# A change to a kernel

A Trainium2 kernel in raw Bass. Each change is traced through the code before it is run; then its result is given, and at the end why.

## The inputs

The reference program's inputs, by name, type and shape:

~~~text
x: float32 [6250, 128]
src: int32 [100000]
dst: int32 [100000]
edge_attr_128: float32 [100000, 128]
edge_attr_16: float32 [100000, 16]
edge_weight: float32 [100000]
L0_gnn_Wm1: float32 [306, 128]
L0_gnn_bm1: float32 [128]
L0_gnn_Wm2: float32 [128, 128]
L0_gnn_bm2: float32 [128]
L0_gnn_Wm3: float32 [128, 128]
L0_gnn_bm3: float32 [128]
L0_gnn_Wu1: float32 [256, 128]
L0_gnn_bu1: float32 [128]
L0_gnn_Wu2: float32 [128, 128]
L0_gnn_bu2: float32 [128]
L0_gnn_Wi1: float32 [128, 128]
L0_gnn_bi1: float32 [128]
L0_gnn_Wi2: float32 [128, 128]
L0_gnn_bi2: float32 [128]
L1_gnn_att_w: float32 [1, 384]
L1_gnn_att_b: float32 [1]
~~~

## The kernel

This version passes the check below. Parts that the changes do not touch are left out, as marked.

~~~python
N, E, H = 6250, 100000, 128
P = 128
NB = 49
NP = NB * P
ME = 512
M = 196
LASTB = E - ME
MASKED = (M * ME - E) // 4
TR = 6400
K = 4
RAD = 50
GRP = 4
W = 128
TOP = NP - W
NE, NGP, NOD = 6, 3, 6
FORCE = None
def edge0(m):
    return min(m * ME, LASTB)
class Plan:
    SEMS = {}
    def __init__(self, nc, ctx, prefix):
        self.nc, self.ctx, self.prefix = nc, ctx, prefix
        self.queues = {k: [] for k in ("pe", "act", "dve", "pool", "sp")}
        self.counts, self.owner = {}, {}
    def op(self, eng, fn, *waits, inc=None, n=1):
        if inc is not None:
            if inc not in self.counts:
                self.SEMS[self.prefix + inc] = self.ctx.enter_context(self.nc.semaphore(self.prefix + inc))
                self.counts[inc], self.owner[inc] = 0, eng
            assert self.owner[inc] == eng, inc
            self.counts[inc] += n
        self.queues[eng].append((fn, [w for w in waits if w is not None], inc, n))
        return self.at(inc) if inc is not None else None
    def at(self, inc):
        return (self.prefix + inc, self.counts[inc]) if inc in self.counts else None
    def run(self, eng, e, seen):
        for fn, waits, inc, n in self.queues[eng]:
            for name, value in waits:
                if seen.get(name, 0) < value:
                    e.wait_ge(self.SEMS[name], value)
                    seen[name] = value
            ins = fn()
            if inc is not None:
                ins.then_inc(self.SEMS[self.prefix + inc], n)
def gnn_kernel(nc, A, out):
# ... lines 46 to 49 left out
    ALU, ACT, AX = mybir.AluOpType, mybir.ActivationFunctionType, mybir.AxisListType
    V, S, T, G, SP = nc.vector, nc.scalar, nc.tensor, nc.gpsimd, nc.sync
    COEFF = -0.5 / (10.0 / 49.0) ** 2
    ctx = ExitStack()
    with ctx:
        pc = Plan(nc, ctx, "c_")
        op = pc.op
        def sb(name, shape, dt=f32):
            return ctx.enter_context(nc.sbuf_tensor(name, shape, dt))
        def dr(name, shape, dt=f32):
            return nc.dram_tensor(name, shape, dt, kind="Internal").ap()
        class Region:
            def __init__(self, name, size):
                self.t, self.size, self.off = sb(name, [P, size]), size, 0
            def take(self, shape, dt=f32):
                n = 1
                for k in shape:
                    n *= k
                words = n if dt != bf16 else n // 2
                assert self.off + words <= self.size
                v = self.t[:, self.off:self.off + words]
                self.off += words
                if dt != f32:
                    v = v.bitcast(dt)
                if len(shape) == 2:
                    v = v.rearrange("p (a b) -> p a b", a=shape[0])
                if len(shape) == 3:
                    v = v.rearrange("p (a b c) -> p a b c", a=shape[0], b=shape[1])
                return v
        banks = [ctx.enter_context(nc.psum_tensor(f"bank{i}", [P, 512], f32)) for i in range(8)]
# ... lines 80 to 82 left out
        acch, acce = ra.t[:, 0:NP], ra.t[:, NP:2 * NP]
        cst = sb("cst", [P, 264])
        ident, iota = cst[:, 0:128], cst[:, 128:256]
        thr, wcol, dummy, noff = (cst[:, 256 + i:257 + i] for i in range(4))
        identb = sb("identb", [P, P], bf16)
        iotab = sb("iotab", [P, P], bf16)
        onesb = sb("onesb", [P, P], bf16)
        zerob = sb("zerob", [P, 160], bf16)
        lo = {k: sb("lo_" + k, [P, 4, M]) for k in "sd"}
        hi = {k: sb("hi_" + k, [P, 4, M]) for k in "sd"}
# ... lines 93 to 95 left out
        ce = sb("ce", [P, 4, M])
        baser = sb("baser", [1, M + 1], i32)
        wm1a = sb("wm1a", [P, 2, H])
        wc = [sb(f"wc{i}", [P, H]) for i in range(2)]
        wm2 = sb("wm2", [P, H])
# ... lines 101 to 108 left out
        bm2r = sb("bm2r", [P, 4, H], bf16)
        attw = sb("attw", [P, 3, H])
        attb = sb("attb", [P, 1])
# ... lines 112 to 118 left out
        ring = Region("ring", 17000)
        ptab, qtab = dr("ptab", [NP, 3 * H], bf16), dr("qtab", [NP, 3 * H], bf16)
# ... lines 121 to 136 left out
        ring.off = 0
        def load(dst, src, eng="sp", name="ld"):
            e = {"sp": SP, "act": S}[eng]
            return op(eng, lambda: e.dma_start(dst, src), inc=f"{name}_{eng}", n=16)
# ... lines 141 to 174 left out
        wld, cld = pc.at("ld_sp"), pc.at("cst_act")
        def zero_tables(pl, k):
            for i in range(K):
                for j in range(5):
                    v = tabs[k][i].rearrange("(p r) c -> p (r c)", p=P)[:, j * 1280:(j + 1) * 1280]
                    z = pl.op("sp", lambda v=v: SP.dma_start(v, zerof), z0, inc="tz", n=16)
            return z
# ... lines 182 to 292 left out
        tabdone = [pc.at("pt0"), pc.at("pt1")]
# ... lines 294 to 296 left out
        op("pe", lambda: T.matmul(banks[7][:, 0:NB], zerob[:, 0:P], zerob[:, 0:NB], start=True, stop=False,
                                  skip_group_check=True), wready, inc="acc0")
        def tail_norm(pl, state):
            def dv(fn, *w):
                state["dv"] = pl.op("dve", fn, state.get("dv"), *w, inc="nd")
                return state["dv"]
            def ac(fn, *w):
                return pl.op("act", fn, *w, inc="na")
            def rstd(o):
                d = dv(lambda: V.tensor_scalar(o[:, :], mv[:, :, 1], 1e-5, None, ALU.add))
                a = ac(lambda: S.activation(o[:, :], o[:, :], ACT.Sqrt), d)
                return dv(lambda: V.reciprocal(o[:, :], o[:, :]), a)
            return dv, ac, rstd
# ... lines 310 to 334 left out
        def image_scale(dv, ac):
            d = dv(lambda: V.tensor_scalar(nb[1][:, :], nb[1][:, :], 1e-30, None, ALU.max))
            a = ac(lambda: S.activation(nb[2][:, :], nb[1][:, :], ACT.Sqrt), d)
            a = ac(lambda: S.activation(nb[4][:, :], nb[2][:, :], ACT.Tanh), a)
            dv(lambda: V.reciprocal(nb[5][:, :], nb[2][:, :]), a)
            dv(lambda: V.tensor_tensor(nb[5][:, :], nb[5][:, :], nb[4][:, :], ALU.mult))
            dv(lambda: V.tensor_scalar(nb[4][:, :], nb[4][:, :], 1e-15, None, ALU.max))
            dv(lambda: V.reciprocal(nb[4][:, :], nb[4][:, :]))
            dv(lambda: V.tensor_scalar(nb[4][:, :], nb[4][:, :], 0.996, 1.0, ALU.mult, ALU.min))
            dv(lambda: V.tensor_tensor(nb[5][:, :], nb[5][:, :], nb[4][:, :], ALU.mult))
        def radial_load(pl, g, wb, free):
            h = GRP // 2
            for half in range(2):
                for c in range(h):
                    e0 = edge0(g * GRP + half * h + c)
                    t = pl.op("sp", lambda half=half, c=c, e0=e0: SP.dma_start(
                        wb[64 * half:64 * half + 64, c, :],
                        A["edge_weight"][e0:e0 + ME].rearrange("(o e) -> o e", o=1).to_broadcast([64, ME])), free,
                        inc=f"wb{g % 2}", n=16)
            return t
        def radial(pl, wb, rd, loaded, free):
            a = pl.op("act", lambda: S.activation(wb, wb, ACT.Square, bias=noff), loaded, inc="rsq")
            return pl.op("act", lambda: S.activation(rd.rearrange("p c (s e) -> p c e s", s=4),
                                                     wb.rearrange("p c (e s) -> p c e s", s=4), ACT.Exp, scale=COEFF), a, free,
                         inc="rex")
        pf = Plan(nc, ctx, "f_")
        fo = pf.op
        rx.off = rt.off = ra.off = ring.off = 0
        gp = [rx.take([4, 3 * H], bf16) for _ in range(NGP)]
        rad = [rx.take([2, ME]) for _ in range(2)]
        wbc = [rx.take([2, ME]) for _ in range(2)]
        qw = [ring.take([3 * H], bf16) for _ in range(3)]
        ea = [ring.take([4, H]) for _ in range(NE)]
        prod = ring.take([4, H])
        ohd = [ring.take([4, W]) for _ in range(NOD)]
        ohl = [ring.take([4, P], bf16) for _ in range(2)]
        ohh = [ring.take([4, P], bf16) for _ in range(3)]
        ohtd = [ring.take([4, P], bf16) for _ in range(2)]
        ohts = [ring.take([8, P], bf16) for _ in range(2)]
        ohlf = [ring.take([4, P]) for _ in range(2)]
        sel = [ring.take([4, P]) for _ in range(2)]
        idf = ring.take([4])
        idx = [ring.take([4], i32) for _ in range(3)]
        mk = ring.take([4, 52])
        oha = [ring.take([4, NB]) for _ in range(2)]
        lg, at = [ring.take([4]) for _ in range(2)], [ring.take([4]) for _ in range(2)]
        bwin = [ring.take([4], bf16) for _ in range(3)]
        at0 = ring.off
        h1 = [ring.take([ME]) for _ in range(2)]
        val = [ring.take([4, H]) for _ in range(2)]
        ring.off = at0
        nu, nt_, nz, nr = [[ring.take([2, H]) for _ in range(2)] for _ in range(4)]
        assert ring.off == at0 + 2048
        rs = [ring.take([4, H]) for _ in range(3)]
        tch = [ra.t[:, i * 2048:(i + 1) * 2048].rearrange("p (k b f) -> p k b f", k=K, b=4) for i in range(3)]
        sup = xT.rearrange("p (b f) -> p b f", b=NB)
        TN = M + 4
        N5 = TN + 29
        PLAIN = N5 + 17 + 3 - M
        items = [("A", m) for m in range(M)] + [("B", m) for m in range(PLAIN)]
        late = 0
        for m in range(PLAIN, M):
            items.append(("BA", m))
            while late * (M - PLAIN) < PLAIN * (m - PLAIN + 1):
                items.append(("T", late))
                late += 1
        k = {}
        free = {}
        def base(e, m):
            return e.value_load(baser[0:1, m:m + 1], min_val=0, max_val=TOP)
        z = fo("pool", lambda: G.memset(ra.t[:, :], 0.0), tz, b3, *start, inc="zacc")
        for r in range(3):
            fo("dve", lambda r=r: V.memset(ohh[r], 0.0), *start, *tabdone, inc="zh")
            zh = pf.at("zh")
            k["ohh", r - 3] = fo("dve", lambda r=r: V.memset(ohh[r][:, :, NB:NB + 3], 1.0), zh, inc="zh")
        def prefetch(i):
            if i >= len(items) or items[i][0] == "T":
                return
            m = items[i][1]
            e0, v = edge0(m), ea[i % NE]
            k["ea", i] = fo("sp", lambda: SP.dma_start(
                v, A["edge_attr_128"][e0:e0 + ME, :].rearrange("(p s) f -> p s f", s=4)), *tabdone,
                *k.get(("eafree", i - NE), ()), inc=f"ea{i % NE}", n=16)
        def gather(i):
            if i >= len(items) or items[i][0] != "A":
                return
            m, v = items[i][1], gp[i % NGP]
            for s in range(4):
                k["gp", i] = fo("pool", lambda s=s: G.indirect_dma_start(
                    out=v[:, s, :], out_offset=None, in_=ptab[:, :],
                    in_offset=bass.IndirectOffsetOnAxis(ap=gis[:, s, m:m + 1], axis=0)),
                    cols, *tabdone, pc.at("xt"), k.get(("h1p", i - NGP)), inc=f"gp{i % NGP}", n=16)
        def s0(i):
            kind, m = items[i]
            src = "d" if kind == "A" else "s"
            if kind == "A":
                v = ea[i % NE]
                k["dot"] = fo("dve", lambda: V.tensor_tensor(prod, v, attw[:, 2:3, :].to_broadcast([P, 4, H]), ALU.mult),
                              k["ea", i], k.get("ce"), inc="dot")
                k["eafree", i] = [k["dot"]]
                q = qw[i % 3]
                k["qw", i] = fo("sp", lambda: SP.dma_start(q, qtab[bass.ds(base(SP, m), W), :]), *tabdone,
                                k.get(("h1p", i - 3)), inc=f"qw{i % 3}", n=16)
            elif kind in ("BA", "T"):
                q = bwin[i % 3]
                k["bw", i] = fo("sp", lambda: SP.dma_start(q, btab[bass.ds(base(SP, m), W), :]), k["btab"],
                                k.get(("gat", i - 3)), inc=f"bw{i % 3}", n=16)
            o, l, h = ohd[i % NOD], ohl[i % 2], ohh[i % 3]
            for s in range(4):
                k["od", i] = fo("dve", lambda s=s: V.tensor_scalar(o[:, s, :], iota, rel[:, s, m:m + 1], None, ALU.is_equal),
                                k.get(("odfree", i - NOD)), *start, inc="od")
            for s in range(4):
                fo("dve", lambda s=s: V.tensor_scalar(l[:, s, :], iotab[:, :], lo[src][:, s, m:m + 1], None, ALU.is_equal),
                   *k.get(("olfree", i - 2), ()), inc="ol")
            for s in range(4):
                k["oh", i] = fo("dve", lambda s=s: V.tensor_scalar(h[:, s, 0:NB], iotab[:, 0:NB], hi[src][:, s, m:m + 1], None,
                                                                   ALU.is_equal), k.get(("ohh", i - 3)),
                                *k.get(("ohhfree", i - 3), ()), inc="ol")
            if kind == "A":
                k["ce"] = fo("dve", lambda: V.tensor_reduce(ce[:, :, m], prod, AX.X, ALU.add), k["dot"], inc="ce")
        def s1(i):
            kind, m = items[i]
            o, l, h = ohd[i % NOD], ohl[i % 2], ohh[i % 3]
            if kind != "A":
                bk = banks[1][:, :].bitcast(bf16).rearrange("p (a e) -> p a e", a=8)
                n = 4 if kind == "T" else 8
                for s in range(n):
                    w = l[:, s, :] if s < 4 else h[:, s - 4, :]
                    p = fo("pe", lambda s=s, w=w: T.transpose(bk[:, s, :], w, identb[:, :]), k["oh", i], free.get(1), inc="ots")
                ot = ohts[i % 2]
                free[1] = k["ots", i] = fo("act", lambda: S.copy(ot[:, 0:n, :], bk[:, 0:n, :]), p, k.get(("otsfree", i - 2)),
                                           inc="otsc")
            if kind != "B":
                for s in range(4):
                    p2 = fo("pe", lambda s=s: T.transpose(banks[3][:, s * P:(s + 1) * P], o[:, s, :], ident), k["od", i],
                            free.get(3), inc="otd")
                k["odfree", i] = p2
                od = ohtd[i % 2]
                free[3] = k["otd", i] = fo("act", lambda: S.copy(od.rearrange("p s e -> p (s e)"), banks[3][:, :]), p2,
                                           k.get(("otdfree", i - 2)), inc="otdc")
            if kind != "T":
                bank, c0_ = (banks[7], 0) if kind == "A" else (banks[0], 0)
                for s in range(4):
                    p = fo("pe", lambda s=s: T.matmul(bank[:, c0_:c0_ + NB], l[:, s, :], h[:, s, 0:NB], start=False, stop=False,
                                                      skip_group_check=True), k["oh", i], inc="cnt")
            k["olfree", i] = [p]
            k["ohhfree", i] = [p]
            if kind in ("BA", "T"):
                f = ohlf[i % 2]
                k["olf", i] = fo("act", lambda: S.copy(f, l), k["oh", i], k.get(("smm", i - 2)), inc="olf")
                k["olfree", i] = [p, k["olf", i]]
        def s2(i):
            kind, m = items[i]
            if kind == "A":
                g, od, q, hh = gp[i % NGP], ohtd[i % 2], qw[i % 3], h1[i % 2]
                half, c = divmod(m % GRP, GRP // 2)
                rd = rad[(m // GRP) % 2]
                fo("pe", lambda: T.matmul(banks[1][:, :], wc[half][:, :], rd[:, c, :], start=True, stop=False,
                                          skip_group_check=True), k["rad", m // GRP], free.get(1), inc="h1p")
                for u in range(3):
                    k["otdfree", i] = fo("pe", lambda u=u: T.matmul(
                        banks[1][:, :], q[:, u * H:(u + 1) * H], od.rearrange("p s e -> p (s e)"), start=False, stop=False,
                        skip_group_check=True), k["otd", i], k["qw", i], inc="h1p")
                for s in range(4):
                    for u in range(3):
                        p = fo("pe", lambda s=s, u=u: T.matmul(banks[1][:, s * P:(s + 1) * P], g[:, s, u * H:(u + 1) * H],
                                                               identb[:, :], start=False, stop=(u == 2),
                                                               skip_group_check=True), k["gp", i], inc="h1p")
                k["h1p", i] = k["radused", m // GRP] = p
                free[1] = k["h1", i] = fo("act", lambda: S.activation(hh, banks[1][:, :], ACT.Silu), p, k.get(("h2p", i - 2)),
                                          inc="h1")
                return
            ot, od, h = ohts[i % 2], ohtd[i % 2], ohh[i % 3]
            if kind != "T":
                sl = sel[i % 2]
                for s in range(4):
                    for u in range(2):
                        p = fo("pe", lambda s=s, u=u: T.matmul(
                            banks[2][:, s * P:(s + 1) * P], ot[:, 4 * u + s, :], ot[:, 4 * u + s, :],
                            start=(s == 0 and u == 0), stop=(u == 1), skip_group_check=True), k["ots", i], free.get(2),
                            inc="selp")
                k["otsfree", i] = p
                free[2] = k["sel", i] = fo("act", lambda: S.activation(sl.rearrange("p s e -> p (s e)"), banks[2][:, :],
                                                                       ACT.Relu, bias=neg4[:, :]), p, k.get(("rp", i - 2)),
                                           neg4z, inc="sel")
            if kind != "B":
                bw = bwin[i % 3]
                for s in range(4):
                    for u in range(3):
                        fo("pe", lambda s=s, u=u: T.matmul(banks[7][:, s * 52:s * 52 + NB], ot[:, s, :], abp[:, 0, u, :],
                                                           start=(s == 0 and u == 0), stop=(u == 2), skip_group_check=True),
                           k["ots", i], k["abp"], free.get(7), inc="gat")
                for s in range(4):
                    p = fo("pe", lambda s=s: T.matmul(banks[7][:, s * 52 + NB:s * 52 + 52], od[:, s, :], bw[:, 0:3],
                                                      start=False, stop=True, skip_group_check=True), k["otd", i], k["bw", i],
                           inc="gat")
                k["otsfree", i] = k["otdfree", i] = k["gat", i] = p
                lgi, ati, oi = lg[i % 2], at[i % 2], oha[i % 2]
                free[7] = d = fo("dve", lambda: V.tensor_tensor(mk, banks[7][:, 0:208].rearrange("p (s b) -> p s b", s=4),
                                                                h[:, :, 0:52], ALU.mult), p, k.get("mkr"), inc="mk")
                k["mkr"] = d = fo("dve", lambda: V.tensor_reduce(lgi, mk, AX.X, ALU.add), d, k.get(("at", i - 2)), inc="mk")
                d = fo("dve", lambda: V.tensor_tensor(lgi, lgi, ce[:, :, m], ALU.add), d, inc="mk")
                k["at", i] = a = fo("act", lambda: S.activation(ati, lgi, ACT.Sigmoid, bias=attb[:, :]), d,
                                    k.get(("oha", i - 2)), inc="at")
                k["atdve", i] = a
        def s2b(i):
            if items[i][0] not in ("BA", "T"):
                return
            ati, oi, h = at[i % 2], oha[i % 2], ohh[i % 3]
            k["oha", i] = fo("dve", lambda: V.tensor_tensor(
                oi, h[:, :, 0:NB], ati.rearrange("p (s o) -> p s o", o=1).to_broadcast([P, 4, NB]), ALU.mult), k["at", i],
                k.get(("smm", i - 2)), inc="oha")
            k["ohhfree", i] = k.get(("ohhfree", i), []) + [k["oha", i]]
        def s3(i):
            kind, m = items[i]
            if kind == "A":
                hh, v = h1[i % 2], val[i % 2]
                fo("pe", lambda: T.matmul(banks[2][:, :], onesb[:, :], bm2r[:, :, :].rearrange("p s f -> p (s f)"), start=True,
                                          stop=False, skip_group_check=True), free.get(2), inc="h2p")
                for s in range(4):
                    p = fo("pe", lambda s=s: T.matmul(banks[2][:, s * P:(s + 1) * P], hh[:, s * P:(s + 1) * P], wm2[:, :],
                                                      start=False, stop=True, skip_group_check=True), k["h1", i], inc="h2p")
                k["h2p", i] = p
                free[2] = k["h2", i] = fo("act", lambda: S.activation(v.rearrange("p s f -> p (s f)"), banks[2][:, :], ACT.Silu),
                                          p, k.get(("w", i - 2)), inc="h2")
                return
            if kind != "B":
                f, oi = ohlf[i % 2], oha[i % 2]
                for s in range(4):
                    k["smm", i] = k["sdone"] = fo("pe", lambda s=s: T.matmul(
                        banks[0][:, 98:147], f[:, s, :], oi[:, s, :], start=False, stop=False, skip_group_check=True),
                        k["olf", i], k["oha", i], inc="smm")
            if kind == "T":
                return
            v, o, sl, r, ix = ea[i % NE], ohd[i % NOD], sel[i % 2], rs[state["nsc"] % 3], idx[state["nsc"] % 3]
            j = state["nsc"]
            state["nsc"] += 1
            for s in range(4):
                fo("pe", lambda s=s: T.matmul(banks[4][:, 0:W], v[:, s, :], o[:, s, :], start=(s == 0), stop=(s == 3),
                                              skip_group_check=True), k["ea", i], k["od", i], *free.get(4, ()), inc="rp")
            for s in range(4):
                fo("pe", lambda s=s: T.matmul(banks[4][:, 128 + s:129 + s], sl[:, s, :], wcol, start=False, stop=True,
                                              skip_group_check=True), k["sel", i], inc="rp")
            p1 = pf.at("rp")
            for s in range(4):
                p = fo("pe", lambda s=s: T.matmul(banks[5][:, s * P:(s + 1) * P], sl[:, s, :], v[:, s, :], start=(s == 0),
                                                  stop=True, skip_group_check=True), free.get(5), inc="rp")
            k["rp", i] = k["odfree", i] = p
            k["eafree", i] = [p]
            gone = [k.get(("sc", j - 3, s)) for s in range(4)]
            free[5] = a = fo("act", lambda: S.copy(r.rearrange("p s f -> p (s f)"), banks[5][:, :]), p, *gone, k.get("wlast"),
                             inc="rs")
            k["idf"] = d = fo("dve", lambda: V.scalar_tensor_tensor(out=idf, in0=banks[4][:, 128:132], scalar=thr,
                                                                    in1=mds[:, :, m], op0=ALU.is_lt, op1=ALU.mult), p1,
                              k.get("idx"), inc="idf")
            k["idx"] = x = fo("dve", lambda: V.tensor_scalar(ix, idf, dummy, None, ALU.add), d, *gone, inc="idx")
            def add():
                w = acce[:, bass.ds(base(V, m), W)]
                return V.tensor_tensor(w, w, banks[4][:, 0:W], ALU.add)
            k["acce"] = e = fo("dve", add, p1, z, k.get("acce"), inc="acce")
            free[4] = [d, e]
            for s in range(4):
                tb = tabs["s"][s]
                k["sc", j, s] = fo("pool", lambda s=s, tb=tb: G.indirect_dma_start(
                    out=tb[:, :], out_offset=bass.IndirectOffsetOnAxis(ap=ix[:, s:s + 1], axis=0), in_=r[:, s, :],
                    in_offset=None, compute_op=ALU.add), a, x, tz, k.get(("sc", j - 1, s)), inc=f"sc{s}", n=16)
        def s4(i):
            kind, m = items[i]
            if kind != "A":
                return
            v, o = val[i % 2], ohd[i % NOD]
            for s in range(4):
                p = fo("pe", lambda s=s: T.matmul(banks[4][:, 0:W], v[:, s, :], o[:, s, :], start=(s == 0), stop=(s == 3)),
                       k["h2", i], *free.get(4, ()), inc="w")
            k["w", i] = k["wlast"] = k["odfree", i] = p
            def add():
                w = acch[:, bass.ds(base(V, m), W)]
                return V.tensor_tensor(w, w, banks[4][:, 0:W], ALU.add)
            k["acch"] = d = fo("dve", add, p, z, k.get("acch"), inc="acch")
            free[4] = [d]
        pairs = [list(range(2 * j, min(2 * j + 2, NB))) for j in range(25)]
        def n0(j):
            bl = pairs[j]
            for u, b in enumerate(bl):
                fo("pe", lambda u=u, b=b: T.matmul(banks[3][:, u * P:(u + 1) * P], xT[:, b * P:(b + 1) * P], wu1[:, 0, :],
                                                   start=(u == 0), stop=False, skip_group_check=True), free.get(3), k["acch"],
                   inc="n0")
                fo("pe", lambda u=u: T.matmul(banks[3][:, u * P:(u + 1) * P], onesb[:, :], bias3[:, 2, :], start=False,
                                              stop=False, skip_group_check=True), inc="n0")
                p = fo("pe", lambda u=u, b=b: T.matmul(banks[3][:, u * P:(u + 1) * P], acch[:, b * P:(b + 1) * P], w31[:, :],
                                                       start=False, stop=True, skip_group_check=True), inc="n0")
            t = nz[j % 2]
            for u, b in enumerate(bl):
                d = fo("dve", lambda u=u, b=b: V.scalar_tensor_tensor(
                    out=t[:, u, :], in0=vbc[:, :], scalar=acc[:, 1, b:b + 1], in1=banks[3][:, u * P:(u + 1) * P], op0=ALU.mult,
                    op1=ALU.add), p, k["cntd"], k.get(("nu", j - 2)), k["wlast"], inc="nz")
            free[3] = d
            o, n = nu[j % 2], len(bl)
            k["nu", j] = fo("act", lambda: S.activation(o[:, 0:n, :], t[:, 0:n, :], ACT.Silu), d, k.get(("n1", j - 2)),
                            inc="nu")
        def n1(j):
            bl, o, t = pairs[j], nu[j % 2], nt_[j % 2]
            for u in range(len(bl)):
                p = fo("pe", lambda u=u: T.transpose(banks[6][:, u * P:(u + 1) * P], o[:, u, :], ident), k["nu", j],
                       free.get(6), inc="n1")
            k["n1", j] = p
            n = len(bl)
            free[6] = k["nt", j] = fo("dve", lambda: V.tensor_copy(t[:, 0:n, :], banks[6][:, 0:n * P].rearrange(
                "p (u f) -> p u f", u=n)), p, k.get(("n2", j - 2)), inc="nt")
        def n2(j):
            n, t, r = len(pairs[j]), nt_[j % 2], nr[j % 2]
            k["n2", j] = p = fo("pe", lambda: T.matmul(banks[7][:, 0:n * P], w21[:, :], t[:, 0:n, :], start=True, stop=True),
                                k["nt", j], free.get(7), inc="n2")
            free[7] = k["nr", j] = fo("act", lambda: S.activation(r[:, 0:n, :], banks[7][:, 0:n * P].rearrange(
                "p (u f) -> p u f", u=n), ACT.Silu, bias=b21[:, :]), p, k.get(("n3", j - 2)), inc="nr")
# ... lines 650 to 667 left out
        def n5(b):
            d = fdv(lambda: V.tensor_scalar(x_sb[:, b, :], x_sb[:, b, :], mv[:, b, 0:1], nb[0][:, b:b + 1], ALU.subtract,
                                            ALU.mult))
            fdv(lambda: V.tensor_tensor_reduce(out=junk, in0=x_sb[:, b, :], in1=x_sb[:, b, :], scale=1.0, scalar=0.0,
                                               op0=ALU.mult, op1=ALU.add, accum_out=nb[1][:, b:b + 1]))
            for j in range(2):
                fdv(lambda j=j: V.tensor_tensor_reduce(out=junk, in0=x_sb[:, b, :], in1=attw[:, j, :], scale=1.0, scalar=0.0,
                                                       op0=ALU.mult, op1=ALU.add, accum_out=ab[j][:, b:b + 1]))
        def nodes(t):
            if t == TN:
                k["cntd"] = fo("dve", lambda: V.tensor_copy(acc[:, 1, :], banks[7][:, 0:NB]), pf.at("cnt"), inc="cntd")
                free[7] = k["cntd"]
                for b0 in range(0, full, 12):
                    fo("sp", lambda b0=b0: SP.dma_start(x_sb[:, b0:b0 + 12, :], A["x"][b0 * P:(b0 + 12) * P, :].rearrange(
                        "(b p) f -> p b f", p=P)), k["h1p", M - 1], k["rad", M // GRP - 1], inc="x", n=16)
                zz = fo("dve", lambda: V.memset(x_sb[96:128, full, :], 0.0), k["h1p", M - 1], k["rad", M // GRP - 1],
                        inc="cntd")
                k["x"] = fo("sp", lambda: SP.dma_start(x_sb[0:N - full * P, full, :], A["x"][full * P:N, :]), zz, inc="x",
                            n=16)
            for c, f in ((3, n3), (2, n2), (1, n1), (0, n0)):
                if 0 <= t - TN - c < 25:
                    f(t - TN - c)
            if t == N5 - 1:
                frstd(nb[0])
            if N5 <= t < N5 + 17:
                for b in range(3 * (t - N5), min(3 * (t - N5) + 3, NB)):
                    n5(b)
            if t == N5 + 17:
                log_scale(fdv, fac)
                d = k["abp"] = fdv(lambda: V.tensor_copy(bt[:, :, 0:3], abp[:, 1, :, :].rearrange("p k b -> p b k")))
                k["btab"] = fo("sp", lambda: SP.dma_start(btab.rearrange("(b p) c -> p b c", p=P), bt[:, :, :]), d, inc="bt",
                               n=16)
        def radials(t):
            g, r = divmod(t + 6, GRP)
            if r == 0 and 0 <= g < M // GRP:
                k["wb", g] = radial_load(pf, g, wbc[g % 2], k.get(("rad", g - 2)) or pc.at("xt"))
            g, r = divmod(t + 2, GRP)
            if r == 0 and 0 <= g < M // GRP:
                k["rad", g] = radial(pf, wbc[g % 2], rad[g % 2], k["wb", g], k.get(("radused", g - 2)))
        st6, junk = sb("st6", [P, 2, 6]), prod[:, 0, :]
        neg4 = sb("neg4", [P, 1])
        neg4z = fo("dve", lambda: V.memset(neg4[:, :], -4.0), inc="neg4")
        ni = len(items)
        for t in range(-6, ni + 5):
            for c, f in ((4, s4), (3, s3), (2, s2), (1, s1)):
                if 0 <= t - c < ni:
                    f(t - c)
            if 0 <= t < ni:
                s0(t)
            if 0 <= t - 2 < ni:
                s2b(t - 2)
            nodes(t)
            radials(t)
            if t + 2 >= 0:
                prefetch(t + 2)
            if t + 1 >= 0:
                gather(t + 1)
        dv, ac, rstd = fdv, fac, frstd
        state["dv"] = pf.at("acce")
        dv(lambda: V.tensor_copy(acc[:, 0, :], banks[0][:, 0:NB]), pf.at("cnt"), pf.at("smm"), k.get("idx"), k.get("mkr"))
        dv(lambda: V.tensor_scalar(rcnt[:, :, :], acc[:, 0:2, :], 1.0, None, ALU.max))
        dv(lambda: V.reciprocal(rcnt[:, :, :], rcnt[:, :, :]))
        dv(lambda: V.tensor_scalar(acc[:, 2, :], banks[0][:, 98:147], 1.0, None, ALU.add))
        dv(lambda: V.tensor_tensor(nb[3][:, :], nb[3][:, :], acc[:, 2, :], ALU.mult))
        ready = state["dv"]
        sq = None
        sdone = [k["sc", M - 1, s] for s in range(4)]
        for q in range(13):
            n = min(4, NB - 4 * q)
            tc_ = tch[q % 3]
            for i in range(K):
                tt = fo("sp", lambda i=i, q=q, n=n, tc_=tc_: SP.dma_start(
                    tc_[:, i, 0:n, :], tabs["s"][i][4 * q * P:(4 * q + n) * P, :].rearrange("(b p) f -> p b f", p=P)),
                    *sdone, ready, k.get(("tc", q - 3)), inc=f"tc{q % 3}", n=16)
            bk, bd = banks[1 + q % 2], banks[5 + q % 2]
            for u in range(n):
                p2 = fo("pe", lambda u=u, q=q, bd=bd: T.transpose(bd[:, u * P:(u + 1) * P], acce[:, (4 * q + u) * P:
# ... lines 745 to 800 left out
        def body(name, e):
            seen = {}
            pc.run(name, e, seen)
            e.wait_ge(Plan.SEMS[flag[0]], flag[1])
            ok = e.value_load(baser[0:1, M:M + 1], min_val=0, max_val=1)
            with e.If(ok == 1):
                pf.run(name, e, dict(seen))
            with e.Else():
                pg.run(name, e, dict(seen))
        @block.sync
        def _(e):
            body("sp", e)
        @block.gpsimd
        def _(e):
            body("pool", e)
        @block.scalar
        def _(e):
            body("act", e)
        @block.vector
        def _(e):
            body("dve", e)
        @block.tensor
        def _(e):
            body("pe", e)
_INS = ['x', 'src', 'dst', 'edge_attr_128', 'edge_weight', 'L0_gnn_Wm1', 'L0_gnn_bm1', 'L0_gnn_Wm2', 'L0_gnn_bm2',
# ... lines 826 to 840 left out
def kernel(**inputs):
# ... lines 842 to 847 left out
    for name in _INS + ["consts"]:
        a = consts() if name == "consts" else _np.ascontiguousarray(inputs[name])
        arrays[f"in_{name}"] = a
        args[name] = nc.dram_tensor(f"in_{name}", a.shape, _mybir.dt.from_np(a.dtype), kind="ExternalInput").ap()
    out = nc.dram_tensor("out_0", (6250, 128), _mybir.dt.float32, kind="ExternalOutput").ap()
# ... lines 853 to 856 left out
~~~

## The check

Each version is built for the chip and then run in the instruction-level simulator with its race detector on. The run must end, and the outputs must be finite and agree with the reference within bounds. A version can fail by a data race, a semaphore race, a deadlock, NaN or inf, wrong values, a read of memory that it has not written, or a refusal by the build. The simulator fills memory that was never written with NaN and refuses most reads of bytes that still belong to an earlier tile.

## Change 1, to the kernel above

~~~diff
--- before.py
+++ after.py
@@ -12,7 +12,7 @@
 GRP = 4
 W = 128
 TOP = NP - W
-NE, NGP, NOD = 6, 3, 6
+NE, NGP, NOD = 5, 3, 6
 FORCE = None
 def edge0(m):
     return min(m * ME, LASTB)
@@ -352,8 +352,9 @@
                         A["edge_weight"][e0:e0 + ME].rearrange("(o e) -> o e", o=1).to_broadcast([64, ME])), free,
                         inc=f"wb{g % 2}", n=16)
             return t
-        def radial(pl, wb, rd, loaded, free):
-            a = pl.op("act", lambda: S.activation(wb, wb, ACT.Square, bias=noff), loaded, inc="rsq")
+        def radial_square(pl, wb, loaded):
+            return pl.op("act", lambda: S.activation(wb, wb, ACT.Square, bias=noff), loaded, inc="rsq")
+        def radial(pl, wb, rd, a, free):
             return pl.op("act", lambda: S.activation(rd.rearrange("p c (s e) -> p c e s", s=4),
                                                      wb.rearrange("p c (e s) -> p c e s", s=4), ACT.Exp, scale=COEFF), a, free,
                          inc="rex")
@@ -367,9 +368,9 @@
         ea = [ring.take([4, H]) for _ in range(NE)]
         prod = ring.take([4, H])
         ohd = [ring.take([4, W]) for _ in range(NOD)]
-        ohl = [ring.take([4, P], bf16) for _ in range(2)]
-        ohh = [ring.take([4, P], bf16) for _ in range(3)]
-        ohtd = [ring.take([4, P], bf16) for _ in range(2)]
+        ohl = [ring.take([4, P], bf16) for _ in range(4)]
+        ohh = [ring.take([4, P], bf16) for _ in range(4)]
+        ohtd = [ring.take([4, P], bf16) for _ in range(3)]
         ohts = [ring.take([8, P], bf16) for _ in range(2)]
         ohlf = [ring.take([4, P]) for _ in range(2)]
         sel = [ring.take([4, P]) for _ in range(2)]
@@ -388,7 +389,7 @@
         rs = [ring.take([4, H]) for _ in range(3)]
         tch = [ra.t[:, i * 2048:(i + 1) * 2048].rearrange("p (k b f) -> p k b f", k=K, b=4) for i in range(3)]
         sup = xT.rearrange("p (b f) -> p b f", b=NB)
-        TN = M + 4
+        TN = M + 6
         N5 = TN + 29
         PLAIN = N5 + 17 + 3 - M
         items = [("A", m) for m in range(M)] + [("B", m) for m in range(PLAIN)]
@@ -403,10 +404,10 @@
         def base(e, m):
             return e.value_load(baser[0:1, m:m + 1], min_val=0, max_val=TOP)
         z = fo("pool", lambda: G.memset(ra.t[:, :], 0.0), tz, b3, *start, inc="zacc")
-        for r in range(3):
+        for r in range(4):
             fo("dve", lambda r=r: V.memset(ohh[r], 0.0), *start, *tabdone, inc="zh")
             zh = pf.at("zh")
-            k["ohh", r - 3] = fo("dve", lambda r=r: V.memset(ohh[r][:, :, NB:NB + 3], 1.0), zh, inc="zh")
+            k["ohh", r - 4] = fo("dve", lambda r=r: V.memset(ohh[r][:, :, NB:NB + 3], 1.0), zh, inc="zh")
         def prefetch(i):
             if i >= len(items) or items[i][0] == "T":
                 return
@@ -439,22 +440,22 @@
                 q = bwin[i % 3]
                 k["bw", i] = fo("sp", lambda: SP.dma_start(q, btab[bass.ds(base(SP, m), W), :]), k["btab"],
                                 k.get(("gat", i - 3)), inc=f"bw{i % 3}", n=16)
-            o, l, h = ohd[i % NOD], ohl[i % 2], ohh[i % 3]
+            o, l, h = ohd[i % NOD], ohl[i % 4], ohh[i % 4]
+            for s in range(4):
+                fo("dve", lambda s=s: V.tensor_scalar(l[:, s, :], iotab[:, :], lo[src][:, s, m:m + 1], None, ALU.is_equal),
+                   *k.get(("olfree", i - 4), ()), inc="ol")
+            for s in range(4):
+                k["oh", i] = fo("dve", lambda s=s: V.tensor_scalar(h[:, s, 0:NB], iotab[:, 0:NB], hi[src][:, s, m:m + 1], None,
+                                                                   ALU.is_equal), k.get(("ohh", i - 4)),
+                                *k.get(("ohhfree", i - 4), ()), inc="ol")
             for s in range(4):
                 k["od", i] = fo("dve", lambda s=s: V.tensor_scalar(o[:, s, :], iota, rel[:, s, m:m + 1], None, ALU.is_equal),
                                 k.get(("odfree", i - NOD)), *start, inc="od")
-            for s in range(4):
-                fo("dve", lambda s=s: V.tensor_scalar(l[:, s, :], iotab[:, :], lo[src][:, s, m:m + 1], None, ALU.is_equal),
-                   *k.get(("olfree", i - 2), ()), inc="ol")
-            for s in range(4):
-                k["oh", i] = fo("dve", lambda s=s: V.tensor_scalar(h[:, s, 0:NB], iotab[:, 0:NB], hi[src][:, s, m:m + 1], None,
-                                                                   ALU.is_equal), k.get(("ohh", i - 3)),
-                                *k.get(("ohhfree", i - 3), ()), inc="ol")
             if kind == "A":
                 k["ce"] = fo("dve", lambda: V.tensor_reduce(ce[:, :, m], prod, AX.X, ALU.add), k["dot"], inc="ce")
         def s1(i):
             kind, m = items[i]
-            o, l, h = ohd[i % NOD], ohl[i % 2], ohh[i % 3]
+            o, l, h = ohd[i % NOD], ohl[i % 4], ohh[i % 4]
             if kind != "A":
                 bk = banks[1][:, :].bitcast(bf16).rearrange("p (a e) -> p a e", a=8)
                 n = 4 if kind == "T" else 8
@@ -469,9 +470,9 @@
                     p2 = fo("pe", lambda s=s: T.transpose(banks[3][:, s * P:(s + 1) * P], o[:, s, :], ident), k["od", i],
                             free.get(3), inc="otd")
                 k["odfree", i] = p2
-                od = ohtd[i % 2]
+                od = ohtd[i % 3]
                 free[3] = k["otd", i] = fo("act", lambda: S.copy(od.rearrange("p s e -> p (s e)"), banks[3][:, :]), p2,
-                                           k.get(("otdfree", i - 2)), inc="otdc")
+                                           k.get(("otdfree", i - 3)), inc="otdc")
             if kind != "T":
                 bank, c0_ = (banks[7], 0) if kind == "A" else (banks[0], 0)
                 for s in range(4):
@@ -479,32 +480,35 @@
                                                       skip_group_check=True), k["oh", i], inc="cnt")
             k["olfree", i] = [p]
             k["ohhfree", i] = [p]
-            if kind in ("BA", "T"):
-                f = ohlf[i % 2]
+        def s3c(i):
+            if items[i][0] in ("BA", "T"):
+                f, l = ohlf[i % 2], ohl[i % 4]
                 k["olf", i] = fo("act", lambda: S.copy(f, l), k["oh", i], k.get(("smm", i - 2)), inc="olf")
-                k["olfree", i] = [p, k["olf", i]]
+                k["olfree", i] = k["olfree", i] + [k["olf", i]]
         def s2(i):
             kind, m = items[i]
             if kind == "A":
-                g, od, q, hh = gp[i % NGP], ohtd[i % 2], qw[i % 3], h1[i % 2]
+                g, od, q, hh = gp[i % NGP], ohtd[i % 3], qw[i % 3], h1[i % 2]
+                bi = (1, 5)[i % 2]
+                bk = banks[bi]
                 half, c = divmod(m % GRP, GRP // 2)
                 rd = rad[(m // GRP) % 2]
-                fo("pe", lambda: T.matmul(banks[1][:, :], wc[half][:, :], rd[:, c, :], start=True, stop=False,
-                                          skip_group_check=True), k["rad", m // GRP], free.get(1), inc="h1p")
+                fo("pe", lambda: T.matmul(bk[:, :], wc[half][:, :], rd[:, c, :], start=True, stop=False,
+                                          skip_group_check=True), k["rad", m // GRP], free.get(bi), inc="h1p")
                 for u in range(3):
                     k["otdfree", i] = fo("pe", lambda u=u: T.matmul(
-                        banks[1][:, :], q[:, u * H:(u + 1) * H], od.rearrange("p s e -> p (s e)"), start=False, stop=False,
+                        bk[:, :], q[:, u * H:(u + 1) * H], od.rearrange("p s e -> p (s e)"), start=False, stop=False,
                         skip_group_check=True), k["otd", i], k["qw", i], inc="h1p")
                 for s in range(4):
                     for u in range(3):
-                        p = fo("pe", lambda s=s, u=u: T.matmul(banks[1][:, s * P:(s + 1) * P], g[:, s, u * H:(u + 1) * H],
+                        p = fo("pe", lambda s=s, u=u: T.matmul(bk[:, s * P:(s + 1) * P], g[:, s, u * H:(u + 1) * H],
                                                                identb[:, :], start=False, stop=(u == 2),
                                                                skip_group_check=True), k["gp", i], inc="h1p")
                 k["h1p", i] = k["radused", m // GRP] = p
-                free[1] = k["h1", i] = fo("act", lambda: S.activation(hh, banks[1][:, :], ACT.Silu), p, k.get(("h2p", i - 2)),
+                free[bi] = k["h1", i] = fo("act", lambda: S.activation(hh, bk[:, :], ACT.Silu), p, k.get(("h2p", i - 2)),
                                           inc="h1")
                 return
-            ot, od, h = ohts[i % 2], ohtd[i % 2], ohh[i % 3]
+            ot, od, h = ohts[i % 2], ohtd[i % 3], ohh[i % 4]
             if kind != "T":
                 sl = sel[i % 2]
                 for s in range(4):
@@ -529,18 +533,17 @@
                                                       start=False, stop=True, skip_group_check=True), k["otd", i], k["bw", i],
                            inc="gat")
                 k["otsfree", i] = k["otdfree", i] = k["gat", i] = p
-                lgi, ati, oi = lg[i % 2], at[i % 2], oha[i % 2]
+                lgi = lg[i % 2]
                 free[7] = d = fo("dve", lambda: V.tensor_tensor(mk, banks[7][:, 0:208].rearrange("p (s b) -> p s b", s=4),
                                                                 h[:, :, 0:52], ALU.mult), p, k.get("mkr"), inc="mk")
                 k["mkr"] = d = fo("dve", lambda: V.tensor_reduce(lgi, mk, AX.X, ALU.add), d, k.get(("at", i - 2)), inc="mk")
-                d = fo("dve", lambda: V.tensor_tensor(lgi, lgi, ce[:, :, m], ALU.add), d, inc="mk")
-                k["at", i] = a = fo("act", lambda: S.activation(ati, lgi, ACT.Sigmoid, bias=attb[:, :]), d,
-                                    k.get(("oha", i - 2)), inc="at")
-                k["atdve", i] = a
+                k["lg", i] = fo("dve", lambda: V.tensor_tensor(lgi, lgi, ce[:, :, m], ALU.add), d, inc="mk")
         def s2b(i):
             if items[i][0] not in ("BA", "T"):
                 return
-            ati, oi, h = at[i % 2], oha[i % 2], ohh[i % 3]
+            lgi, ati, oi, h = lg[i % 2], at[i % 2], oha[i % 2], ohh[i % 4]
+            k["at", i] = fo("act", lambda: S.activation(ati, lgi, ACT.Sigmoid, bias=attb[:, :]), k["lg", i],
+                            k.get(("oha", i - 2)), inc="at")
             k["oha", i] = fo("dve", lambda: V.tensor_tensor(
                 oi, h[:, :, 0:NB], ati.rearrange("p (s o) -> p s o", o=1).to_broadcast([P, 4, NB]), ALU.mult), k["at", i],
                 k.get(("smm", i - 2)), inc="oha")
@@ -548,22 +551,17 @@
         def s3(i):
             kind, m = items[i]
             if kind == "A":
-                hh, v = h1[i % 2], val[i % 2]
-                fo("pe", lambda: T.matmul(banks[2][:, :], onesb[:, :], bm2r[:, :, :].rearrange("p s f -> p (s f)"), start=True,
-                                          stop=False, skip_group_check=True), free.get(2), inc="h2p")
+                hh, v, bi = h1[i % 2], val[i % 2], (2, 6)[i % 2]
+                bk = banks[bi]
+                fo("pe", lambda: T.matmul(bk[:, :], onesb[:, :], bm2r[:, :, :].rearrange("p s f -> p (s f)"), start=True,
+                                          stop=False, skip_group_check=True), free.get(bi), inc="h2p")
                 for s in range(4):
-                    p = fo("pe", lambda s=s: T.matmul(banks[2][:, s * P:(s + 1) * P], hh[:, s * P:(s + 1) * P], wm2[:, :],
+                    p = fo("pe", lambda s=s: T.matmul(bk[:, s * P:(s + 1) * P], hh[:, s * P:(s + 1) * P], wm2[:, :],
                                                       start=False, stop=True, skip_group_check=True), k["h1", i], inc="h2p")
                 k["h2p", i] = p
-                free[2] = k["h2", i] = fo("act", lambda: S.activation(v.rearrange("p s f -> p (s f)"), banks[2][:, :], ACT.Silu),
+                free[bi] = k["h2", i] = fo("act", lambda: S.activation(v.rearrange("p s f -> p (s f)"), bk[:, :], ACT.Silu),
                                           p, k.get(("w", i - 2)), inc="h2")
                 return
-            if kind != "B":
-                f, oi = ohlf[i % 2], oha[i % 2]
-                for s in range(4):
-                    k["smm", i] = k["sdone"] = fo("pe", lambda s=s: T.matmul(
-                        banks[0][:, 98:147], f[:, s, :], oi[:, s, :], start=False, stop=False, skip_group_check=True),
-                        k["olf", i], k["oha", i], inc="smm")
             if kind == "T":
                 return
             v, o, sl, r, ix = ea[i % NE], ohd[i % NOD], sel[i % 2], rs[state["nsc"] % 3], idx[state["nsc"] % 3]
@@ -582,8 +580,7 @@
             k["rp", i] = k["odfree", i] = p
             k["eafree", i] = [p]
             gone = [k.get(("sc", j - 3, s)) for s in range(4)]
-            free[5] = a = fo("act", lambda: S.copy(r.rearrange("p s f -> p (s f)"), banks[5][:, :]), p, *gone, k.get("wlast"),
-                             inc="rs")
+            free[5] = a = fo("act", lambda: S.copy(r.rearrange("p s f -> p (s f)"), banks[5][:, :]), p, *gone, inc="rs")
             k["idf"] = d = fo("dve", lambda: V.scalar_tensor_tensor(out=idf, in0=banks[4][:, 128:132], scalar=thr,
                                                                     in1=mds[:, :, m], op0=ALU.is_lt, op1=ALU.mult), p1,
                               k.get("idx"), inc="idf")
@@ -607,11 +604,22 @@
                 p = fo("pe", lambda s=s: T.matmul(banks[4][:, 0:W], v[:, s, :], o[:, s, :], start=(s == 0), stop=(s == 3)),
                        k["h2", i], *free.get(4, ()), inc="w")
             k["w", i] = k["wlast"] = k["odfree", i] = p
+        def s4b(i):
+            m = items[i][1]
+            if items[i][0] != "A":
+                return
             def add():
                 w = acch[:, bass.ds(base(V, m), W)]
                 return V.tensor_tensor(w, w, banks[4][:, 0:W], ALU.add)
-            k["acch"] = d = fo("dve", add, p, z, k.get("acch"), inc="acch")
+            k["acch"] = d = fo("dve", add, k["w", i], z, k.get("acch"), inc="acch")
             free[4] = [d]
+        def s4s(i):
+            if items[i][0] in ("BA", "T"):
+                f, oi = ohlf[i % 2], oha[i % 2]
+                for s in range(4):
+                    k["smm", i] = k["sdone"] = fo("pe", lambda s=s: T.matmul(
+                        banks[0][:, 98:147], f[:, s, :], oi[:, s, :], start=False, stop=False, skip_group_check=True),
+                        k["olf", i], k["oha", i], inc="smm")
         pairs = [list(range(2 * j, min(2 * j + 2, NB))) for j in range(25)]
         def n0(j):
             bl = pairs[j]
@@ -703,25 +711,27 @@
                 k["wb", g] = radial_load(pf, g, wbc[g % 2], k.get(("rad", g - 2)) or pc.at("xt"))
             g, r = divmod(t + 2, GRP)
             if r == 0 and 0 <= g < M // GRP:
-                k["rad", g] = radial(pf, wbc[g % 2], rad[g % 2], k["wb", g], k.get(("radused", g - 2)))
+                k["rsq", g] = radial_square(pf, wbc[g % 2], k["wb", g])
+            g, r = divmod(t + 1, GRP)
+            if r == 0 and 0 <= g < M // GRP:
+                k["rad", g] = radial(pf, wbc[g % 2], rad[g % 2], k["rsq", g], k.get(("radused", g - 2)))
         st6, junk = sb("st6", [P, 2, 6]), prod[:, 0, :]
         neg4 = sb("neg4", [P, 1])
         neg4z = fo("dve", lambda: V.memset(neg4[:, :], -4.0), inc="neg4")
         ni = len(items)
-        for t in range(-6, ni + 5):
-            for c, f in ((4, s4), (3, s3), (2, s2), (1, s1)):
-                if 0 <= t - c < ni:
+        ATT, ROW, ALL = ("BA", "T"), ("B", "BA"), ("A", "B", "BA", "T")
+        STAGES = ((6, ("A",), s4), (4, ATT, s4s), (0, ALL, s0), (6, ("A",), s4b), (3, ROW, s3), (5, ("A",), s3), (3, ATT, s2b),
+                  (3, ("A",), s2), (2, ("B", "BA", "T"), s2), (1, ALL, s1), (3, ATT, s3c))
+        for t in range(-6, ni + 7):
+            for c, kinds, f in STAGES:
+                if 0 <= t - c < ni and items[t - c][0] in kinds:
                     f(t - c)
-            if 0 <= t < ni:
-                s0(t)
-            if 0 <= t - 2 < ni:
-                s2b(t - 2)
             nodes(t)
             radials(t)
-            if t + 2 >= 0:
-                prefetch(t + 2)
             if t + 1 >= 0:
-                gather(t + 1)
+                prefetch(t + 1)
+            if t >= 0:
+                gather(t)
         dv, ac, rstd = fdv, fac, frstd
         state["dv"] = pf.at("acce")
         dv(lambda: V.tensor_copy(acc[:, 0, :], banks[0][:, 0:NB]), pf.at("cnt"), pf.at("smm"), k.get("idx"), k.get("mkr"))
~~~

### Trace

1. The hunks in order.
- `NE` goes 6 to 5: `ea` slots and the `ea{i%5}` semaphores.
- `radial` is split into `radial_square` and Exp.
- `ohl` goes to 4 slots, `ohh` to 4, `ohtd` to 3.
- `TN` becomes M+6, and the `ohh` init loop runs 4 times.
- `s0` is reordered (l, h, then od) with distances of 4.
- `s1` uses the new slots; the `ohlf` copy moves to `s3c`.
- A-kind `s2` alternates banks 1/5 and A-kind `s3` alternates banks 2/6. Sigmoid moves to `s2b`, smm to `s4s`, acch to `s4b`, and the `wlast` wait on `rs` is dropped.
- The main loop becomes the `STAGES` table, with new offsets and an order inside each trip. `prefetch` moves to t+1 and `gather` to t.

2. Ring space, in words: qw 576, ea 2560, prod 512, ohd 3072, ohl 1024, ohh 1024, ohtd 768, ohts 1024, ohlf 1024, sel 1024, small pieces 638. That gives at0 = 13246. Adding 2048 for h1/val gives 15294, and 1536 for rs gives 16830. The limit is 17000, so `take` does not assert.

3. What do the waits depend on? Waits are read from `k` while the Python runs, so `k.get(...)` gives None if the stage that writes the key is emitted later. A wait is therefore dropped silently when stage order moves. Every reuse distance must be checked against trip t and the position in `STAGES`: s4, s4s, s0, s4b, s3 ROW, s3 A, s2b, s2 A, s2 others, s1, s3c, then prefetch and gather. Recorded waits point only to earlier entries on in-order queues, so no cyclic deadlock follows from them.

4. `ohd`: `s0(i)` wants `odfree(i-6)`. For A, the final value is written by `s4(i-6)` at t = i, and s4 stands before s0 in the table. Item 6: s4(0) is emitted first at t=6, so the wait covers the w matmuls. For B/BA, s3 at offset 3 is earlier still.

5. `ohl`/`ohh`: `s0(i)` wants the free lists of i-4. s1 writes them at t = i-3, and s2b and s3c extend them at t = i-1. All are present. The four memsets set keys -4..-1, matching items 0..3.

6. `ohtd`: s1(i) at t = i+1 wants `otdfree(i-3)`. A-kind s2(i-3) is emitted at t = i, so it is there. Across the B items the key is missing, but the copy waits on a later PE transpose, and PE matmuls complete in order, so the old reads are past.

7. `gp`: `gather(i)` runs at the end of trip i and wants `h1p(i-3)`. A-kind s2(i-3) is emitted in that same trip i, in `STAGES`, before gather. Item 3: s2(0) at t=3, then gather(3). Ordered.

8. `qw`: the same key, but asked for in `s0`. The lines are `q = qw[i % 3]` and `SP.dma_start(q, qtab[...])`, with waits `*tabdone, k.get(("h1p", i - 3))`. The key is written by A-kind s2: `k["h1p", i] = k["radused", m // GRP] = p`. s2 for A now has offset 3, so s2(i-3) is emitted at t = i. In the table, `(0, ALL, s0)` precedes `(3, ("A",), s2)`. Item 3, trip 3: s0(3) asks for `("h1p", 0)`, but s2(0) comes later in trip 3. The result is None. A middle item 100: s0(100) asks for h1p(97), which is emitted later in trip 100; again None. Item 195: h1p(192) likewise. So the wait is gone for every A item. Before, A-kind s2 at offset 2 put h1p(i-3) at trip i-1.

9. Does anything else on the SP queue order the overwrite? SP entries before qw(3) are ea loads 0 to 3, whose `eafree(i-5)` is empty, then qw(0), qw(1), qw(2), plus the radial loads. wb(2), emitted at t=2, waits `rad(0)`, an ACT Exp that depends only on wb(0) and earlier work. None of these waits on a PE h1p matmul. Later, ea(i) waits dot(i-5), a DVE product, and wb(g) waits rad(g-2), which reaches back only to items at least seven behind the next `qw` load. So neither implies h1p(i-3).

10. Consequence: DMA qw(3) writes `qw[0]` while PE's `T.matmul(bk[:, :], q[:, u * H:(u + 1) * H], ...)` for item 0 still has to read it, unordered. DMAs 0 and 3 also write the same bytes with no SP wait on qw0. The Trainium skill's DMA page says two DMAs through the same engine are not ordered, and that only a wait on the completion semaphore orders them. Both also add 16 to `qw0`, so PE's wait for 16 could be met by mixed increments; that is a second defect of the same lost wait. With real timing, item 0 might also read item 3's window, which would give wrong values.

11. `ea`: `prefetch(t+1)` wants eafree(t-4). For A, `dot` was emitted at t-4; for B, s3 at t-1. Where i-5 is a T item the list is empty, but T items stand at least three apart, so a neighbouring SP load has already waited a later rp count than that of i-10.

12. PSUM: A h1 uses bank 1 or 5 with `free.get(bi)`. B transposes at t=197 take bank 1 after h1(194). s3 of B 196 at t=199 takes bank 5 after h1(195), set at t=198. Bank 2 interleaves sel(196), h2(194), sel(197), each behind `free[2]`. n1 takes bank 6 at t=203 behind h2(195). Bank 4: s4 then s4b, and s4b precedes s3 ROW, so `free[4]` is current.

13. Attention pieces: `lg` is guarded by at(i-2), emitted one trip earlier; `oha` and `olf` by smm(i-2) from s4s at t = i+2; h1 by h2p(i-2), as s3 A precedes s2 A in the trip. rad(g) at t=4g-1 finds radused(g-2) complete at 4g-2. `val` also finds its key, and `sel` does where item i-2 is a B or BA; where it is a T the key is missing, but the Relu waits on its own later PE matmuls, and PE matmuls complete in order, so the old reads are past. `bwin` wants gat(i-3), emitted at t=i-1, present. So the lost wait is confined to `qw`.

14. Weighing: one certain fault, from item 3 onward on every schedule, is the unordered overwrite of `qw[i % 3]`. It is met as a data race (write against write or against the PE read). The semaphore mixing on `qw0` and wrong values stand behind it. The forecast is a data race near the start of the main loop.

Verdict before the run: it fails with a data race (chance of passing: 4 in 100).

### Result

The version failed with a data race.

~~~text
RaceCondition: Single-core race (core 0)
WRITE(ring) without proper synchronization with prior op WRITE(ring) that updates f_qw0 to 16, but this WRITE only waited on f_qw0 >= 0. Both are SDMA packets (numbered per (queue, engine) ring, over the whole run, in the order their producers registered them): prior is packets on HWDGE queue of SP (qSPDynamicHW) engines 0,1,2,3,4,5,6,7,8,9,10,11,12,13,14,15 (#106 on engine 0); current is packets on HWDGE queue of SP (qSPDynamicHW) engines 0,1,2,3,4,5,6,7,8,9,10,11,12,13,14,15 (#116 on engine 0): same ring (engine 0), but no packet from #106 up to (not including) #116 carries DMB or WB, and a  [cut]
Prior Instruction I-214 :  SP DMACopy out=[dt.bfloat16@ring_set:[[34000, 128], [1, 384]], R64[SP_bcreg0_lo:SP_bcreg0_hi]] in=[dt.bfloat16@qtab_set:R[SP_tmp_212][[384, 128], [1, 384]], R64[SP_bcreg0_lo:SP_bcreg0_hi]] queue=qSPDynamicHW mode=Copy oob_is_err=True cce_op=AluOpType.bypass single_packet=False ant_dge_precooked=True  update:S[f_qw0]+=16
Current Instruction I-264 :  SP DMACopy out=[dt.bfloat16@ring_set:[[34000, 128], [1, 384]], R64[SP_bcreg0_lo:SP_bcreg0_hi]] in=[dt.bfloat16@qtab_set:R[SP_tmp_262][[384, 128], [1, 384]], R64[SP_bcreg0_lo:SP_bcreg0_hi]] queue=qSPDynamicHW mode=Copy oob_is_err=True cce_op=AluOpType.bypass single_packet=False ant_dge_precooked=True  update:S[f_qw0]+=16
~~~

## Trying a fix

Steps 8 to 10 found this: both writes are `qw[0]` loads on SP, the prior one raising `f_qw0` to 16, and the current one waits only for 0; the message is cut. The repair issues each load in `gather`, after A-kind `s2(i-3)`. A fourth slot needs 17022 words, above 17000.

~~~diff
--- before.py
+++ after.py
@@ -426,4 +426,7 @@
                     in_offset=bass.IndirectOffsetOnAxis(ap=gis[:, s, m:m + 1], axis=0)),
                     cols, *tabdone, pc.at("xt"), k.get(("h1p", i - NGP)), inc=f"gp{i % NGP}", n=16)
+            q = qw[i % 3]
+            k["qw", i] = fo("sp", lambda: SP.dma_start(q, qtab[bass.ds(base(SP, m), W), :]), *tabdone,
+                            k.get(("h1p", i - 3)), inc=f"qw{i % 3}", n=16)
         def s0(i):
             kind, m = items[i]
@@ -434,7 +437,4 @@
                               k["ea", i], k.get("ce"), inc="dot")
                 k["eafree", i] = [k["dot"]]
-                q = qw[i % 3]
-                k["qw", i] = fo("sp", lambda: SP.dma_start(q, qtab[bass.ds(base(SP, m), W), :]), *tabdone,
-                                k.get(("h1p", i - 3)), inc=f"qw{i % 3}", n=16)
             elif kind in ("BA", "T"):
                 q = bwin[i % 3]
~~~

At the end of trip i, `h1p(i-3)` has been recorded by A-kind `s2`, so SP waits for the last reader of the slot, and that reader had waited for the previous load. The consumer `s2(i)` comes three trips later, so its key exists. No space is added. On SP the load now follows `prefetch(i+1)`, and every wait still points to an earlier entry. The main risk is another fault behind this early one, at the change of phases or in left-out lines. Chance of passing: 82 in 100.

The patched version passed the check.

The run confirms that the moved load removes the race and that no second fault shows in the simulator; the patched version was not run on a chip. The patch cures the fault, since SP now waits for the last matmul of `s2(i-3)`. That matmul reads `g`, not `q`, but it follows the slot's last reads on PE, whose matmuls complete in order. No part of the change is lost, but the load now stands behind `prefetch(i+1)` on the SP queue. A separate entry in `STAGES` after A-kind `s2` would do as well.

## Why change 1 failed

A wait looked up with `k.get` exists only if its key was written earlier in emission, and `op` drops a None: a rule of the printed code. Before the change, `s2` at offset 2 set the key one trip earlier.

A chip is exposed too. The Trainium skill's DMA page says that a later DMA on the same queue may complete while an earlier one has not finished writing, and that only a wait on the completion semaphore orders them. Nothing holds the overwrite behind PE's reads of `q`.

The trace in hindsight. The forecast was right. Step 8 decided it, by setting the position of `s0` in `STAGES` against that of A-kind `s2`. Step 9 then ruled out the other SP waits, and step 10 named the write against write that the message prints.

The result settles which access is flagged first: the two DMA writes, before the PE read. Step 10's second defect, mixed increments on `qw0`, comes from the same lost wait, and the patched version does not have it. The patched version moves only the `qw` load and passes, which agrees with step 13, where the lost wait is confined to `qw`.

To carry over. When stages of a software pipeline are reordered and waits are looked up with `k.get` during emission, check for each reused slot that the stage writing the key is emitted before the stage asking for it, within the same trip too, or that another wait or queue order already gives the same order, as in steps 6 and 11.
